# Cross-attention: row-normalization statistics moved from VectorE to ScalarE sums and a GpSimd reciprocal-root chain, with row normalization, refills and start-up loads reordered on ScalarE

A Trainium2 kernel in raw Bass, reviewed for correctness before it was run.

## The reference

~~~python
import numpy as np
import jax
import jax.numpy as jnp
def _softmax(x, axis=-1):
    return jax.nn.softmax(x, axis=axis)
def _gelu(x):
    return jax.nn.gelu(x, approximate=True)
def _silu(x):
    return jax.nn.silu(x)
def _sigmoid(x):
    return jax.nn.sigmoid(x)
def _layernorm(x, axis=-1, eps=1e-05):
    m = jnp.mean(x, axis=axis, keepdims=True)
    v = jnp.var(x, axis=axis, keepdims=True)
    return (x - m) / jnp.sqrt(v + eps)
def _scatter_add(tgt, idx, src, axis=0):
    return tgt.at[idx].add(src)
def _segment_sum(src, seg, n):
    return jax.ops.segment_sum(src, seg, n)
kernel_name = 'mk_perceiver_d1_seqx_r2_fffc05'
def setup_inputs(seed: int=0):
    np.random.seed(seed)
    _w = jnp.asarray
    def _rec_inputs():
        import jax
        import jax.numpy as jnp
        _rk = jax.random.key(seed)
        x = -7.109e-05 + 0.9999 * jax.random.normal(jax.random.fold_in(_rk, 1), (8, 64, 2048), jnp.float32)
        _lenS = 64 - jax.random.randint(jax.random.fold_in(_rk, 7), (8,), 0, max(1, 64 // 4) + 1, jnp.int32)
        _lenS2 = 1601 - jax.random.randint(jax.random.fold_in(_rk, 8), (8,), 0, max(1, 1601 // 4) + 1, jnp.int32)
        _ctx_4096P = jax.random.normal(jax.random.fold_in(_rk, 11), (8, 16, 2048), jnp.float32)
        _ctx_4096c = jax.random.dirichlet(jax.random.fold_in(_rk, 511), 0.3 * jnp.ones((16,), jnp.float32), (8, 1601))
        _ctx_4096t = jnp.einsum('bsk,bkd->bsd', _ctx_4096c, _ctx_4096P)
        _ctx_4096t = _ctx_4096t * jax.lax.rsqrt(jnp.mean(jnp.square(_ctx_4096t)) + 1e-12) * 0.953939
        ctx_4096 = -0.00010331 + 0.999899 * (_ctx_4096t + 0.3 * jax.random.normal(jax.random.fold_in(_rk, 611), (8, 1601, 2048), jnp.float32))
        return (x, ctx_4096)
    x, ctx_4096 = _rec_inputs()
    def _L0_xattn_setup():
        import jax, jax.numpy as jnp
        import numpy as np
        key = jax.random.key(seed)
        k1, k2 = jax.random.split(key)
        B, Lq, Lk, D = (16, 512, 1024, 2048)
        query = jax.random.normal(k1, (B, Lq, D), dtype=jnp.float32)
        key_t = jax.random.normal(k2, (B, Lk, D), dtype=jnp.float32)
        return {'query': query, 'key': key_t}
    _L0_xattn_all = _L0_xattn_setup()
    _L0_xattn_in = {k: v for k, v in _L0_xattn_all.items() if k in ()}
    del _L0_xattn_all
    def _L0_attn_setup():
        import jax, jax.numpy as jnp
        import numpy as np
        NUM_HEADS = 32
        NUM_KV_HEADS = 8
        HEAD_DIM = 128
        key = jax.random.key(seed)
        ks = jax.random.split(key, 5)
        B, S, H = (2, 1024, 2048)
        Dq = NUM_HEADS * HEAD_DIM
        Dkv = NUM_KV_HEADS * HEAD_DIM
        return {'hidden_states': jax.random.normal(ks[0], (B, S, H), jnp.float32), 'w_q': jax.random.normal(ks[1], (H, Dq), jnp.float32) * 0.02, 'w_k': jax.random.normal(ks[2], (H, Dkv), jnp.float32) * 0.02, 'w_v': jax.random.normal(ks[3], (H, Dkv), jnp.float32) * 0.02, 'w_o': jax.random.normal(ks[4], (Dq, H), jnp.float32) * 0.02}
    _L0_attn_all = _L0_attn_setup()
    _L0_attn_in = {k: v for k, v in _L0_attn_all.items() if k in ('w_q', 'w_k', 'w_v', 'w_o')}
    del _L0_attn_all
    def _L0_ffn_setup():
        import jax, jax.numpy as jnp
        import numpy as np
        IN_F = 2048
        OUT_F = 2048
        RANK = 8
        NUM_EXPERTS = 64
        TOP_K = 16
        ROUTER_DIM = 16
        ALPHA = 32
        SCALING = ALPHA / TOP_K
        BOTTLENECK = NUM_EXPERTS * RANK
        key = jax.random.key(seed)
        ks = jax.random.split(key, 5)
        x = jax.random.normal(ks[0], (4, 2048, IN_F), dtype=jnp.float32)
        bound_a = float(np.sqrt(6.0 / IN_F))
        A_w = jax.random.uniform(ks[1], (BOTTLENECK, IN_F), jnp.float32, -bound_a, bound_a)
        B_w = jax.random.normal(ks[2], (OUT_F, BOTTLENECK), dtype=jnp.float32) * 0.02
        Wq_w = jax.random.normal(ks[3], (ROUTER_DIM, IN_F), dtype=jnp.float32) * 0.02
        keys = jax.random.normal(ks[4], (NUM_EXPERTS, ROUTER_DIM), dtype=jnp.float32) * 0.01
        return {'x': x, 'A_w': A_w, 'B_w': B_w, 'Wq_w': Wq_w, 'keys': keys}
    _L0_ffn_all = _L0_ffn_setup()
    _L0_ffn_in = {k: v for k, v in _L0_ffn_all.items() if k in ('A_w', 'B_w', 'Wq_w', 'keys')}
    del _L0_ffn_all
    return {'x': x, 'ctx_4096': ctx_4096, 'L0_attn_w_q': _L0_attn_in['w_q'], 'L0_attn_w_k': _L0_attn_in['w_k'], 'L0_attn_w_v': _L0_attn_in['w_v'], 'L0_attn_w_o': _L0_attn_in['w_o'], 'L0_ffn_A_w': _L0_ffn_in['A_w'], 'L0_ffn_B_w': _L0_ffn_in['B_w'], 'L0_ffn_Wq_w': _L0_ffn_in['Wq_w'], 'L0_ffn_keys': _L0_ffn_in['keys']}
def reference(x, ctx_4096, L0_attn_w_q, L0_attn_w_k, L0_attn_w_v, L0_attn_w_o, L0_ffn_A_w, L0_ffn_B_w, L0_ffn_Wq_w, L0_ffn_keys):
    import jax
    import jax.numpy as jnp
    def _L0_xattn_ref(query, key):
        import jax, jax.numpy as jnp
        import numpy as np
        a = jnp.einsum('bqd,bkd->bqk', query, key)
        e = jax.nn.softmax(a, axis=-1)
        c = jnp.einsum('bqk,bkd->bqd', e, key)
        return c
    def _L0_attn_ref(hidden_states, w_q, w_k, w_v, w_o):
        import jax, jax.numpy as jnp
        import numpy as np
        NUM_HEADS = 32
        NUM_KV_HEADS = 8
        HEAD_DIM = 128
        B, S, _ = hidden_states.shape
        Hq, Hkv, D = (NUM_HEADS, NUM_KV_HEADS, HEAD_DIM)
        g = Hq // Hkv
        scale = D ** (-0.5)
        q = (hidden_states @ w_q).reshape(B, S, Hkv, g, D)
        k = (hidden_states @ w_k).reshape(B, S, Hkv, D)
        v = (hidden_states @ w_v).reshape(B, S, Hkv, D)
        scores = jnp.einsum('bqhgd,bkhd->bhgqk', q, k) * scale
        causal = jnp.tril(jnp.ones((S, S), dtype=bool))
        scores = jnp.where(causal, scores, -jnp.inf)
        probs = jax.nn.softmax(scores.astype(jnp.float32), axis=-1).astype(q.dtype)
        attn = jnp.einsum('bhgqk,bkhd->bqhgd', probs, v)
        attn = attn.reshape(B, S, Hq * D)
        return attn @ w_o
    def _L0_ffn_ref(x, A_w, B_w, Wq_w, keys):
        import jax, jax.numpy as jnp
        import numpy as np
        IN_F = 2048
        OUT_F = 2048
        RANK = 8
        NUM_EXPERTS = 64
        TOP_K = 16
        ROUTER_DIM = 16
        ALPHA = 32
        SCALING = ALPHA / TOP_K
        BOTTLENECK = NUM_EXPERTS * RANK
        q = jnp.einsum('bsd,rd->bsr', x, Wq_w)
        scores = jnp.einsum('bsr,er->bse', q, keys)
        top_vals, top_idx = jax.lax.top_k(scores, TOP_K)
        top_w = jax.nn.softmax(top_vals, axis=-1)
        gate = jnp.sum(jax.nn.one_hot(top_idx, NUM_EXPERTS, dtype=top_w.dtype) * top_w[..., None], axis=-2)
        z = jnp.einsum('bsd,nd->bsn', x, A_w)
        z = z.reshape(*z.shape[:-1], NUM_EXPERTS, RANK)
        z_gated = (z * gate[..., None]).reshape(*z.shape[:-2], BOTTLENECK)
        out = jnp.einsum('bsn,on->bso', z_gated, B_w) * SCALING
        return out
    x = x + _L0_xattn_ref(_layernorm(x, axis=-1), ctx_4096)
    x = x + _L0_attn_ref(_layernorm(x, axis=-1), L0_attn_w_q, L0_attn_w_k, L0_attn_w_v, L0_attn_w_o)
    x = x + _L0_ffn_ref(_layernorm(x, axis=-1), L0_ffn_A_w, L0_ffn_B_w, L0_ffn_Wq_w, L0_ffn_keys)
    return x
_drawn_inputs = setup_inputs
def setup_inputs(seed=0):
    import zlib
    import numpy as np
    out = dict(_drawn_inputs(seed))
    spreads = {}
    factors = {}
    for name, (base, spread) in spreads.items():
        noise = np.random.default_rng([zlib.crc32(name.encode()), seed]).standard_normal(out[name].shape)
        drawn = base * np.exp(spread * noise) if base else spread * noise
        out[name] = jnp.asarray(drawn.astype(out[name].dtype))
    for name, factor in factors.items():
        out[name] = (out[name] * factor).astype(out[name].dtype)
    return out
~~~

## The kernel before

This version passed the check below.

Parts that the change does not touch are left out, as marked.

~~~python
import concourse.bass as bass
from concourse import mybir
from contextlib import ExitStack
from dataclasses import dataclass
F32 = mybir.dt.float32
F32R = mybir.dt.float32r
I32 = mybir.dt.int32
ALU = mybir.AluOpType
ACT = mybir.ActivationFunctionType
AX = mybir.AxisListType
P = 128
B, LQ, D = 8, 64, 2048
LK = 1601
DC = D // P
NCOL = D // 512
EPS = 1e-5
ROWS = B * LQ
RT = ROWS // P
FREE_AT = 16512 + 384
DECODER_AT = FREE_AT + 4 * RT * D
SMALL_AT = DECODER_AT + 112 * 1024
IDENT_AT = DECODER_AT + 170 * 1024
ROWS_HOME = [FREE_AT + 8192, FREE_AT + 16384, FREE_AT + 90112, FREE_AT]
AHEAD_HOME = [FREE_AT + 8192, FREE_AT + 16384, SMALL_AT]
HALVES, SIDES = 2, 2
STAGES = HALVES * B
SQ = 32
UNIT = 13
UNITS = SIDES * STAGES
PLACES = 5
BLOCKS = [UNIT, UNIT - 1]
COLS = [SQ * n for n in BLOCKS]
KEY0 = [0, SIDES * COLS[0]]
LEFT_KEY = LK - 1
assert SIDES * (COLS[0] + COLS[1]) == LEFT_KEY
SIDE_COLS = SQ * UNIT
PIECES = (0, 6, UNIT)
NPIECE = len(PIECES) - 1
EVENTS = NPIECE + 1
LEFT_BLOCK = UNIT - 1
QUADRANTS = P // SQ
WRAP = SQ * (QUADRANTS - 1)
LEFT_AT = COLS[1] + WRAP
QUEUE_QUADS = ((0, 1), (2, 3))
CHUNKS_ALL = DC * STAGES
KT_SLOTS = 5
LEAD = 4
E_GROUPS = [range(4 * g, min(4 * g + 4, UNIT)) for g in range(4)]
PRODUCTS = [[(0, j) for j in range(BLOCKS[0])] + [(1, j) for j in range(BLOCKS[0])],
         [(0, j) for j in range(UNIT)] + [(1, j) for j in range(BLOCKS[1])]]
E_BANKS = (6, 7, None, 6)
Q_BANKS = (7, 6)
TMP = 3
A_OPS, B_OPS = QUADRANTS, SIDES * QUADRANTS
BATCH_OPS = A_OPS + B_OPS
DRAIN_FILL = 36
TILES_OUT = RT - 1
# ... lines 58 to 87 left out
def kernel_program(nc, x, ctx, w_q, w_k, w_v, w_o, a_w, b_w, wq_w, keys, out):
    x1 = nc.dram_tensor("x1_scratch", (ROWS, D), F32, kind="Internal").ap()
    x1_norm = nc.dram_tensor("x1_norm_scratch", ((RT - 1) * P, D), F32, kind="Internal").ap()
    stack = ExitStack()
    with stack:
        row_bn = stack.enter_context(nc.sbuf_tensor("row_bn", [P, RT, NCOL, 6], F32))
        ps = stack.enter_context(nc.psum_tensor("ps", [P, 8, 512], F32))
        ident = nc.alloc_sbuf_tensor_at("ident", [P, P], F32, offset=IDENT_AT)
        ident_ready = stack.enter_context(nc.semaphore("ident_ready"))
# ... lines 97 to 141 left out
def cross_attention(nc, stack, x_rows, ctx, x1, x1_norm, ps, ident, ident_ready, x1_tiles, x1_ahead, row_bn,
                    raw_at, small_end):
    here = [raw_at]
    def sb(name, shape, dt=F32):
        size = 4
        for n in shape[1:]:
# ... lines 148 to 151 left out
    def sem(name):
        return stack.enter_context(nc.semaphore(name))
# ... lines 154 to 156 left out
    q_t = sb("xa_q_t", [P, DC, P])
    kt = sb("xa_kt", [P, KT_SLOTS, SIDES * SIDE_COLS])
    xs = [x_even, sb("xa_x1", [P, D])]
    e_t = sb("xa_e_t", [P, UNIT, P])
    acc = sb("xa_acc", [P, D])
    tmp = sb("xa_tmp", [P, TMP, 512])
    expo = sb("xa_expo", [P, 512])
    mx = sb("xa_mx", [P, 1])
    mx_other = sb("xa_mx_other", [P, 1])
    m = sb("xa_m", [P, HALVES])
    neg = sb("xa_neg", [P, HALVES])
    row_sum = sb("xa_row_sum", [P, HALVES])
    alpha = sb("xa_alpha", [P, 1])
    sums = sb("xa_sums", [P, 1])
    sums_other = sb("xa_sums_other", [P, 1])
    total = sb("xa_total", [P, 1])
    g_b = sb("xa_g_b", [P, 1])
    g_a = sb("xa_g_a", [P, 1])
    bn = sb("xa_bn", [P, NCOL, 6])
    mv = sb("xa_mv", [P, 2])
    rs = sb("xa_rs", [P, 5])
    assert here[0] <= small_end
    raw_in = [[sem(f"xa_raw_in{p}{g}") for g in range(NPIECE)] for p in range(PLACES)]
    left_clear = sem("xa_left_clear")
    x_in = [sem(f"xa_x_in{n}") for n in range(2)]
    ln_ready = sem("xa_ln_ready")
    xn_ready = sem("xa_xn_ready")
    q_done = sem("xa_q_done")
    q_out = sem("xa_q_out")
    kt_ready = sem("xa_kt_ready")
    kt_used = [sem(f"xa_kt_used{a}") for a in range(SIDES)]
    neg_ready = sem("xa_neg_ready")
    e_ready = sem("xa_e_ready")
    et_done = sem("xa_et_done")
    et_out = sem("xa_et_out")
    pv_done = [[sem(f"xa_pv_done{i}{h}") for h in range(SIDES)] for i in range(QUADRANTS)]
    pv_out = sem("xa_pv_out")
    alpha_ready = sem("xa_alpha_ready")
    g_ready = sem("xa_g_ready")
    own_added = sem("xa_own_added")
    tmp_in = sem("xa_tmp_in")
    pool_op = sem("xa_pool_op")
    finished = sem("xa_finished")
    out_ready = sem("xa_out_ready")
    out_norm = sem("xa_out_norm")
    x1_stored = sem("xa_x1_stored")
    norm_stored = sem("xa_norm_stored")
    ahead_in = [sem(f"xa_ahead_in{r}") for r in range(RT - 1)]
# ... lines 205 to 249 left out
    def cross_sync(sp, aside):
        def load_rows(t):
            sp.dma_start(xs[t % 2][:], x_rows[t * P:(t + 1) * P, :]).then_inc(x_in[t % 2], 16)
        load_rows(0)
        for u in range(PLACES):
# ... lines 255 to 258 left out
        for s in range(STAGES - 1):
            if s >= 5 and (s - 5) % 4 == 0:
                t = (s - 5) // 4
                sp.wait_ge(out_norm, t + 1)
                sp.dma_start(x1_norm[t * P:(t + 1) * P, :], xs[t % 2][:]).then_inc(norm_stored, 16)
            for g in range(NPIECE):
                u = SIDES * s + PLACES
# ... lines 266 to 268 left out
                if g == 0 and s >= 4 and s % 4 == 0:
                    t = s // 4 - 1
                    sp.wait_ge(pool_op, BATCH_OPS * (2 * t + 2))
                    sp.dma_start(x1[t * P:(t + 1) * P, :], xs[t % 2][:]).then_inc(x1_stored, 16)
            if s >= 5 and (s - 5) % 4 == 0 and s < 10:
                sp.wait_ge(norm_stored, 16 * ((s - 5) // 4 + 1))
                load_rows((s - 5) // 4 + 2)
            if SIDES * s + 1 + PLACES < UNITS:
                products(sp, s)
                load_unit_piece(sp, 0, SIDES * s + 1 + PLACES, NPIECE - 1)
            if s == STAGES - 3:
                products(sp, s)
                aside(sp, 0)
        products(sp, STAGES - 2)
        sp.wait_ge(pool_op, BATCH_OPS * (B - 1))
        sp.dma_start(x1_tiles[RT - 1][0:LQ, :], xs[1][0:LQ, :]).then_inc(sixth_in, 16)
        sp.wait_ge(norm_stored, 16 * TILES_OUT)
        for r in range(2):
            sp.dma_start(x1_ahead[r][:], x1_norm[r * P:(r + 1) * P, :]).then_inc(ahead_in[r], 16)
        aside(sp, 1)
        both(sp, CHUNKS_ALL)
        sp.dma_start(x1_ahead[2][:], x1_norm[2 * P:3 * P, :]).then_inc(ahead_in[2], 16)
    def cross_scalar(act, aside):
        def normalize_rows(t):
            act.wait_ge(ln_ready, t + 1)
            act.activation(xn[:].rearrange("p (c i r) -> p i c r", i=QUADRANTS, r=SQ),
                           xs[t % 2][:].rearrange("p (i c r) -> p i c r", i=QUADRANTS, r=SQ), ACT.Identity,
                           bias=rs[:, 4:5], scale=rs[:, 0:1]).then_inc(xn_ready, 1)
        def queries_out(b):
            for k in range(2):
                act.wait_ge(q_done, 2 * b + k + 1)
                act.activation(q_t[:, 8 * k:8 * k + 8, own(b)], ps[:, Q_BANKS[k], :].rearrange("p (c q) -> p c q", q=LQ),
                               ACT.Copy).then_inc(q_out, 1)
        def exponentials(s):
            x, n = s % HALVES, COLS[s % HALVES]
            bank = s_bank(s)
            act.wait_ge(neg_ready, s + 1)
            act.activation(expo[:, 0:n], bank[:, 0:n], ACT.Exp, bias=neg[:, x:x + 1], accum_out=row_sum[:, x:x + 1])
            ins = act.activation(expo[:, n:n + WRAP], bank[:, 0:WRAP], ACT.Exp, bias=neg[:, x:x + 1])
            if x == 1:
                ins = act.activation(expo[0:LQ, LEFT_AT:LEFT_AT + 1], bank[0:LQ, n:n + 1], ACT.Exp, bias=neg[0:LQ, 1:2])
            ins.then_inc(e_ready, 1)
            if x == 1:
                act.activation(alpha[:], m[:, 0:1], ACT.Exp, bias=neg[:, 1:2]).then_inc(alpha_ready, 1)
        def probs_out(s):
            for g, js in enumerate(E_GROUPS):
                bank = s_bank(s) if E_BANKS[g] is None else ps[:, E_BANKS[g], :]
                act.wait_ge(et_done, len(E_GROUPS) * s + g + 1)
                act.activation(e_t[:, js.start:js.stop, :], bank[:, 0:P * len(js)].rearrange("p (j q) -> p j q", q=P),
                               ACT.Copy).then_inc(et_out, 1)
        def slot_free(n):
            if n >= TMP:
                act.wait_ge(pool_op, n - TMP + 1)
        def refill(s, g):
            u = SIDES * s + PLACES
            if u < UNITS:
                products(act, s, g)
                load_unit_piece(act, 1, u, g)
        def refill_whole(s):
            u = SIDES * s + 1 + PLACES
            if u < UNITS:
                products(act, s)
                load_unit_piece(act, 1, u, NPIECE - 1)
        def first_half_moved(b):
            for g in range(NPIECE):
                refill(HALVES * b + 1, g)
            act.wait_ge(g_ready, b + 1)
            for k in range(A_OPS):
                slot_free(tmp_no(b, k))
                act.activation(tmp_slot(b, k), acc[part_of(b, k), column(column_of(k))], ACT.Identity,
                               scale=g_a[part_of(b, k), :]).then_inc(tmp_in, 1)
        def evacuate(s):
            b, x = divmod(s, HALVES)
            if x == 0:
                for g in range(NPIECE):
                    refill(s, g)
            refill_whole(s)
            products(act, s)
            for i in range(QUADRANTS):
                if x == 0:
                    act.activation(acc[:, column(i)], ps[:, i, :], ACT.Copy).then_inc(pv_out, 1)
                    continue
                for k in (A_OPS + 2 * i, A_OPS + 2 * i + 1):
                    slot_free(tmp_no(b, k))
                    act.activation(tmp_slot(b, k), ps[part_of(b, k), i, :], ACT.Identity,
                                   scale=g_b[part_of(b, k), :]).then_inc(tmp_in, 1)
        def last_moved():
            b = B - 1
            products(act, STAGES - 1)
            for i in range(QUADRANTS):
                if i < TMP:
                    slot_free(tmp_no(b, A_OPS + i))
                else:
                    act.wait_ge(finished, i - TMP + 1)
                act.activation(tmp_slot(b, A_OPS + i), ps[other(b), i, :], ACT.Identity,
                               scale=g_b[other(b), :]).then_inc(tmp_in, 1)
        for u in range(PLACES):
            for g in pieces_of(u):
                load_unit_piece(act, 1, u, g)
        normalize_rows(0)
        queries_out(0)
        for s in range(STAGES):
            b, x = divmod(s, HALVES)
            exponentials(s)
            probs_out(s)
            if x == 1:
                first_half_moved(b)
            if s == STAGES - 2:
                aside(act, 0)
            if s % 4 == 2 and s < STAGES - 2:
                normalize_rows(s // 4 + 1)
            if s < STAGES - 1:
                evacuate(s)
            else:
                last_moved()
            if x == 0 and b + 1 < B:
                queries_out(b + 1)
            if s >= 4 and s % 4 == 0:
                t = s // 4 - 1
                act.wait_ge(out_ready, t + 1)
                act.wait_ge(x1_stored, 16 * (t + 1))
                act.activation(xs[t % 2][:], xs[t % 2][:], ACT.Identity, bias=rs[:, 4:5],
                               scale=rs[:, 0:1]).then_inc(out_norm, 1)
            if s == STAGES - 2:
                aside(act, 1)
    def cross_gpsimd(pool, aside):
        at = UNIT * place(2) + LEFT_BLOCK
        pool.memset(raw[:, at, :], 0.0).then_inc(left_clear, 1)
        for b in range(B):
            if b == B - 1:
                for n in range(2):
                    aside(pool, n)
            elif b == 0:
                pool.wait_ge(left_clear, 1)
            x = x_tile(b)
            for k in range(BATCH_OPS if b < B - 1 else A_OPS):
                i, n = column_of(k), tmp_no(b, k)
                if k < A_OPS:
                    pool.wait_ge(own_added, A_OPS * b + k + 1)
                pool.wait_ge(tmp_in, n + 1)
                if k == 0 and b:
                    pool.wait_ge(pool_op, n)
                elif k >= A_OPS:
                    pool.wait_ge(pool_op, n if (k - A_OPS) % SIDES else tmp_no(b, i) + 1)
                pool.tensor_tensor(x[own(b), column(i)], x[own(b), column(i)], tmp_slot(b, k), ALU.add).then_inc(pool_op, 1)
    def cross_vector(dve):
        links = [0]
        def link(ins):
            ins.then_inc(chain, 1)
            links[0] += 1
            dve.wait_ge(chain, links[0])
        def layernorm(t, ready):
            for c in range(NCOL):
                ins = dve.bn_stats(bn[:, c, :], xs[t % 2][:, column(c)])
            link(ins)
            link(dve.bn_aggr(mv[:], bn[:]))
            for ins in rsqrt_steps(dve, rs, mv[:, 1:2]):
                link(ins)
            dve.tensor_scalar(rs[:, 4:5], mv[:, 0:1], rs[:, 0:1], -1.0, ALU.mult, ALU.mult).then_inc(ready, 1)
        def rows_in(t):
            dve.wait_ge(x_in[t % 2], 16 * (t // 2 + 1))
            if t:
                dve.wait_ge(out_norm if t > 1 else xn_ready, t - 1 if t > 1 else 1)
            layernorm(t, ln_ready)
        def rows_out(t):
            dve.wait_ge(pool_op, BATCH_OPS * (2 * t + 2))
            dve.wait_ge(xn_ready, t + 2)
            layernorm(t, out_ready)
        def transpose_chunk(n):
            s, c = divmod(n, DC)
            x, nb = s % HALVES, BLOCKS[s % HALVES]
            us = [SIDES * s + a for a in range(SIDES)]
            if c == 0:
                for u in us:
                    for g in range(NPIECE):
                        dve.wait_ge(raw_in[place(u)][g], piece_loads(u, g))
            if n >= KT_SLOTS:
                both(dve, n - KT_SLOTS + 1)
            slot = kt[:, n % KT_SLOTS, :]
            part = slice(SQ * c, SQ * (c + 1))
            at = [UNIT * place(u) for u in us]
            if at[1] == at[0] + UNIT:
                k = UNIT + nb
                dve.transpose(slot[:, 0:SQ * k].rearrange("p (k r) -> p k r", r=SQ),
                              raw[:, at[0]:at[0] + k, part]).then_inc(kt_ready, 1)
                return
            for a, k in ((0, UNIT), (1, nb)):
                ins = dve.transpose(slot[:, a * SIDE_COLS:a * SIDE_COLS + SQ * k].rearrange("p (k r) -> p k r", r=SQ),
                                    raw[:, at[a]:at[a] + k, part])
            ins.then_inc(kt_ready, 1)
        def maxima(s):
# ... lines 460 to 470 left out
            else:
                link(dve.tensor_scalar(m[:, 1:2], mx[:], mx_other[:], m[:, 0:1], ALU.max, ALU.max))
            dve.tensor_scalar(neg[:, x:x + 1], m[:, x:x + 1], -1.0, None, ALU.mult).then_inc(neg_ready, 1)
        def totals(b):
            if b:
                dve.wait_ge(pool_op, BATCH_OPS * b)
            dve.wait_ge(e_ready, HALVES * b + 2)
            dve.wait_ge(alpha_ready, b + 1)
# ... lines 479 to 481 left out
                ins = dve.tensor_copy(sums_other[side(a), :], sums[side(1 - a), :])
            link(ins)
            link(dve.tensor_scalar(total[:], sums[:], sums_other[:], None, ALU.add))
            link(dve.reciprocal(g_b[:], total[:]))
            dve.tensor_scalar(g_a[:], g_b[:], alpha[:], None, ALU.mult).then_inc(g_ready, 1)
            dve.wait_ge(g_ready, b + 1)
            dve.wait_ge(pv_out, QUADRANTS * (b + 1))
            o, x = own(b), x_tile(b)
            for i in range(A_OPS):
                dve.scalar_tensor_tensor(out=x[o, column(i)], in0=acc[o, column(i)], scalar=g_a[o, :],
                                         in1=x[o, column(i)], op0=ALU.mult, op1=ALU.add).then_inc(own_added, 1)
        def last_finish(i):
            o, x, rows = own(B - 1), x_tile(B - 1), x1_tiles[RT - 1]
            link(dve.scalar_tensor_tensor(out=rows[o, column(i)], in0=ps[o, i, :], scalar=g_b[o, :],
                                          in1=x[o, column(i)], op0=ALU.mult, op1=ALU.add))
            dve.wait_ge(tmp_in, tmp_no(B - 1, A_OPS + i) + 1)
            dve.tensor_tensor(rows[o, column(i)], rows[o, column(i)], tmp_slot(B - 1, A_OPS + i), ALU.add).then_inc(finished, 1)
            dve.wait_ge(finished, i + 1)
            ins = dve.bn_stats(row_bn[:, RT - 1, i, :], rows[:, column(i)])
            if i == NCOL - 1:
                link(ins)
        rows_in(0)
        for n in range(CHUNKS_ALL + KT_SLOTS):
            s = n // DC - 1
            if s >= 0 and n % DC == KT_SLOTS - 1:
                maxima(s)
            if s >= 0 and n % DC == LEAD + KT_SLOTS:
                if s % 2:
                    totals(s // 2)
                if s % 4 == 2 and s < STAGES - 2:
                    rows_in(s // 4 + 1)
                if s >= 4 and s % 4 == 0:
                    rows_out(s // 4 - 1)
            if n < CHUNKS_ALL:
                transpose_chunk(n)
        totals(B - 1)
        products(dve, STAGES - 1)
        dve.wait_ge(pool_op, BATCH_OPS * (B - 1) + A_OPS)
        dve.wait_ge(sixth_in, 16)
        for i in range(NCOL):
            last_finish(i)
    def cross_tensor(pe):
        pe.wait_ge(ident_ready, 2)
        def queries(b):
            rows = own(b)
            pe.wait_ge(xn_ready, b // 2 + 1)
            for c in range(DC):
                k = c // 8
                if b and c % 8 == 0:
                    pe.wait_ge(et_out, len(E_GROUPS) * (HALVES * (b - 1)) + (2 if k == 0 else 4))
                out = ps[:, Q_BANKS[k], c % 8 * LQ:(c % 8 + 1) * LQ]
                ins = pe.transpose(out, xn[rows, c * P:(c + 1) * P], ident[rows, rows])
                if c % 8 == 7:
                    ins.then_inc(q_done, 1)
# ... lines 536 to 568 left out
        def bank_free(s, i):
# ... lines 570 to 572 left out
            else:
                pe.wait_ge(tmp_in, tmp_no(b, A_OPS + 2 * i + 1) + 1)
        def values(s):
            x = s % HALVES
# ... lines 577 to 612 left out
QUADS = DC // 4
NORM_T = RT * QUADS
# ... lines 615 to 622 left out
FIRST_ORDER = first_order()
FIRST_BANK = {(0, 0): 4, (0, 1): 5, (0, 2): 6, (0, 3): 3, (1, 0): 7, (1, 1): 1, (1, 2): 2, (1, 3): 4}
# ... lines 625 to 632 left out
GROUPS, HG, HD = 8, 4, 128
SCALE = HD ** -0.5
PROJ = ["k", "q0", "v", "q1", "q2", "q3"]
NP = len(PROJ)
NI = NP + NCOL
UNIT_SM = 2 * RT * 2
ENDING_WO = [0, 1, 3, 2]
HALF_D = D // 2
PARTS = 7
WO_HALVES = 2 * PARTS
EARLY_P = 4
TURN_W = NP + 1 + WO_HALVES
TURN_BANKS = 2 * WO_HALVES
TURN_SUMS = 8
ADD0 = 3
A_OF = [0, 1, 2, 4, 3, 6, 5]
BANK_OF = ["x", "z", "y", "x", "y", "x", "x"]
BANKS = [{"x": 0, "y": 2, "z": 4}, {"x": 4, "y": 2, "z": 0}]
ROWS_OF = [0, 0, 1, 1, 1, 1, 0]
COLS_OF = [0, 0, 1, 0, 0, 1, 1]
FROM_RAW = {0: (0, 0), 1: (0, 1), 6: (1, 1)}
SPLIT_ORDER = list(range(PARTS))
PLACE_OF = [0, 1, 2, 0, 1, 2, 3]
HELD_BY = [(0, 3), (0, 4), (0, 5), (1, 0), (1, 1), (1, 2), (0, 6)]
EXPERTS, RANK, RD, TOP = 64, 8, 16, 16
NZ = EXPERTS * RANK
ZC = NZ // P
SCALING = 2.0
ITEMS = ZC + NCOL
WQ_LO, WQ_W = 32, 48
EARLY = 3 * P
KIB = 1024
# ... lines 665 to 669 left out
T_ORDER = transpose_order()
T_N = {v: n for n, v in enumerate(T_ORDER)}
T_BANKS = 3
def decoder(nc, stack, x1, w_q, w_k, w_v, w_o, a_w, b_w, wq_w, keys, ps, ident, ident_ready, rows, ahead, row_bn,
# ... lines 674 to 676 left out
    def sem(name):
        return stack.enter_context(nc.semaphore(name))
# ... lines 679 to 817 left out
    LAST = GROUPS - 1
    ALL_PROJ = NP * GROUPS
    RING_ITEMS = NP + NI * LAST
    RING_W = NP + TURN_W * (LAST - 1) + NI
    WO_BEFORE = TURN_BANKS * (LAST - 1) + NCOL * RT
# ... lines 823 to 882 left out
    def first_split(act, n):
        act.wait_ge(w_in[n], 16)
        act.activation(w_hi[:, n, :], raw[:, 1, :], ACT.Copy).then_inc(w_hi_done, 1)
    def decoder_sync(sp):
        w_k_v = w_k.rearrange("(c p) n -> p c n", p=P)
# ... lines 888 to 890 left out
        def turn(g):
# ... lines 892 to 904 left out
            for n, src in enumerate(srcs):
# ... lines 906 to 932 left out
                if isinstance(g, int) and g == 0 and n == 4:
                    sp.wait_ge(nt_done, NORM_T)
                    sp.wait_ge(over.stored, 16 * TILES_OUT)
                    for r in range(RT - 1):
                        sp.dma_start(rows[r][:], x1[r * P:(r + 1) * P, :]).then_inc(rows_in, 16)
            if isinstance(g, int) and g == 0:
                sp.wait_ge(w_lo_done, NP - 1)
# ... lines 940 to 1031 left out
    def decoder_scalar(act):
        def split(g, n):
# ... lines 1034 to 1036 left out
            else:
                act.wait_ge(wo_bank, banks0(g) + RT * (n - 1 - NP))
            act.activation(w_hi[:, n % 2, :], raw[:, n % 2, :], ACT.Copy).then_inc(w_hi_done, 1)
        def next_split(g, n):
            act.wait_ge(w_in[n], 8 * item0(g + 1) + 16)
            act.wait_ge(wo_bank, banks0(g) + 2 * (WO_HALVES - 2 + 2 * n))
            act.activation(w_hi[:, n, :], raw[:, n, :], ACT.Copy).then_inc(w_hi_done, 1)
        def split_between(g):
            act.wait_ge(w_in[0], 8 * (item0(g) + load_no(g, EARLY_P)) + 16)
            for k, p in enumerate((3, 4)):
                act.wait_ge(wo_bank, banks0(g) + 2 * p + 2)
                part = slice(k * HALF_D, (k + 1) * HALF_D)
                act.activation(w_hi[:, 0, part], raw[:, 0, part], ACT.Copy).then_inc(w_hi_done, 1)
            act.wait_ge(w_in[1], 8 * (item0(g) + load_no(g, EARLY_P)) + 16)
            act.wait_ge(wo_bank, banks0(g) + 2 * PARTS)
            act.activation(w_hi[:, 1, :], raw[:, 1, :], ACT.Copy).then_inc(w_hi_done, 1)
        def split_half(g, j, p):
            if p in FROM_RAW:
# ... lines 1055 to 1060 left out
            else:
                act.wait_ge(proj_done, NP * g + EARLY_P - 1 + 2 * j + PLACE_OF[p] // 2)
            act.activation(half_slot(w_hi, p), half_source(p), ACT.Copy).then_inc(w_hi_done, 1)
        def first_high(n):
            q, r = FIRST_ORDER[n]
            act.wait_ge(nt_done, n + 1)
            act.activation(h_at(h_hi, q, r), quad(ps, first_bank(q, r)), ACT.Copy).then_inc(nt_hi, 1)
        for n in range(2 * (RT - 1)):
            first_high(n)
        act.wait_ge(x1_ln_ready, 1)
        act.activation(normed[:, 1, 0:D // 2], rows[RT - 1][:, 0:D // 2], ACT.Identity, bias=shift[:, RT - 1:RT],
                       scale=rs_w[:, 0, RT - 1:RT]).then_inc(x1_norm_act, 1)
        for n in range(2 * (RT - 1), NORM_T):
            first_high(n)
# ... lines 1075 to 1077 left out
        def probs_t(g):
            act.wait_ge(pt_done, g)
            act.activation(p_t[:], ps_p, ACT.Copy).then_inc(pt_out, 1)
        def heads_out(g, half):
            for b2 in range(2):
                act.wait_ge(pv_done, 4 * (g - 1) + 2 * half + b2 + 1)
                act.activation(o_rows(o_hi, half, b2), o_ps(b2), ACT.Copy).then_inc(o_hi_done, 1)
        def heads_copy(g, half):
            for b2 in range(2):
                act.wait_ge(pv_done, 4 * (g - 1) + 2 * half + b2 + 1)
                act.activation(o_fresh(half, b2), o_ps(b2 - 4 * half), ACT.Copy).then_inc(o_copied, 1)
        def heads_high(g):
            act.wait_ge(o_sums, 4 * g)
            act.activation(a_hi[:, 0:4, :, :], a_o[:], ACT.Copy).then_inc(a_hi_done, 1)
            act.activation(a_hi[:, 4:6, :, :], a_s[:], ACT.Copy).then_inc(a_hi_done, 1)
            act.activation(a_hi[:, 6:7, :, :], a_t[:], ACT.Copy).then_inc(a_hi_done, 1)
        def projections(g):
            n_wo = kind(g)[1]
# ... lines 1096 to 1098 left out
            for n, what in enumerate(PROJ):
                act.wait_ge(proj_done, NP * g + n + 1)
                dst = {"k": k_t, "v": v_t}.get(what)
                dst = q_t[:, :, int(what[1]), :] if dst is None else dst[:].rearrange("p (b q) -> p b q", q=LQ)
                act.activation(dst, ps_mm[:, n % 2, :].rearrange("p (b q) -> p b q", q=LQ), ACT.Copy).then_inc(proj_out, 1)
                if n_wo and what == "k":
                    probs_t(g)
# ... lines 1106 to 1110 left out
                if what == "q1":
                    act.wait_ge(vt_done, g + 1)
                    act.activation(v[:], quad(ps_o, 0), ACT.Copy).then_inc(v_out, 1)
                if not n_wo and what == "k":
                    act.wait_ge(wq_done, 1)
                    act.wait_ge(wq_zero, 1)
                    act.activation(wq_t[:, 0:DC * WQ_W].rearrange("p (c r) -> p c r", r=WQ_W)[:, :, 0:RD],
                                   ps_wq[:, 0:DC * RD].rearrange("p (c r) -> p c r", r=RD), ACT.Copy)
                    act.activation(keys_t[:], ps_wq[0:RD, DC * RD:DC * RD + EXPERTS], ACT.Copy).then_inc(wq_hi, 1)
                if by_parts and n + 2 == EARLY_P - 1:
                    split(g, n + 2)
# ... lines 1122 to 1144 left out
        act.wait_ge(s_done, GROUPS)
        act.activation(fourth_hi[:], normed[:, 1, :], ACT.Copy).then_inc(fourth_hi_done, 1)
        split(LAST, NP + 3)
        split(LAST, NP + 4)
        act.wait_ge(w_in[1], 8 * RING_ITEMS + 16)
        act.wait_ge(proj_done, ALL_PROJ)
        act.activation(strip(h_hi), sixteen(raw[:, 1, :]), ACT.Copy).then_inc(w_hi_done, 1)
        heads_out(GROUPS, 0)
        heads_out(GROUPS, 1)
        act.wait_ge(third_in, 16)
        act.wait_ge(wo_bank, WO_BEFORE)
        act.activation(w_hi[:, 1, :], normed[:, 0, :], ACT.Copy).then_inc(third_hi_done, 1)
        def evacuate(what, m, q):
            n = T_N[what, m, q]
            act.wait_ge(t_done, n + 1)
            if what == "h":
                act.activation(h_slot(h_hi, QUADS * m + q), quad(ps_t, n % T_BANKS), ACT.Copy).then_inc(hi_done, 1)
            else:
                act.activation(item_slot(m)[0][:, q * 512:(q + 1) * 512], ps_t[:, n % T_BANKS, :], ACT.Copy).then_inc(hi_done, 1)
        def z_high(a):
            act.wait_ge(z_gated, a + 1)
            act.activation(z_hi[:, a, :], z[:, a % 2, :], ACT.Copy).then_inc(z_hi_done, 1)
        act.wait_ge(fourth_lo_done, 1)
        for q in range(4):
            evacuate("w", 0, q)
        for r in range(RT):
            act.wait_ge(ln_ready, r + 1)
            if r:
                act.wait_ge(t_done, T_N["h", r - 1, 1] + 1)
            act.activation(normed[:, 0, 0:D // 2], rows[r][:, 0:D // 2], ACT.Identity, bias=shift[:, r:r + 1],
                           scale=rs_w[:, 0, r:r + 1]).then_inc(norm_act, 1)
            for q in range(QUADS):
                evacuate("h", r, q)
        for q in range(3):
            evacuate("w", 1, q)
        act.wait_ge(q_done, 1)
        act.activation(q_half[:], ps_r[WQ_LO:WQ_LO + RD, 0, :], ACT.Copy).then_inc(q_half_out, 1)
        evacuate("w", 1, 3)
        act.wait_ge(sc_shifted, 1)
# ... lines 1184 to 1186 left out
        act.wait_ge(gt_done, 1)
        act.activation(gate_t[:], ps_r[0:EXPERTS, 2, :], ACT.Copy).then_inc(gt_out, 1)
        evacuate("w", 2, 2)
        for a in range(ZC):
            act.wait_ge(gx_done, a + 1)
            act.activation(gates[:, a, :], ps_r[:, a % 2, :], ACT.Copy).then_inc(gx_out, 1)
        z_high(0)
        evacuate("w", 2, 3)
# ... lines 1195 to 1200 left out
    def decoder_vector(dve):
# ... lines 1202 to 1208 left out
        dve.tensor_scalar(shift[:, RT - 1:RT], mv[:, RT - 1, 0:1], rs_w[:, 0, RT - 1:RT], -1.0,
                          ALU.mult, ALU.mult).then_inc(x1_ln_ready, 1)
        dve.tensor_scalar(normed[:, 1, D // 2:D], rows[RT - 1][:, D // 2:D], mv[:, RT - 1, 0:1], rs_w[:, 0, RT - 1:RT],
                          ALU.subtract, ALU.mult).then_inc(x1_norm_dve, 1)
        for n in range(NORM_T):
            q, r = n // RT, n % RT
# ... lines 1215 to 1218 left out
        SOFTMAX_LINKS = 4
        dve.wait_ge(mask_ready, 3)
        def softmax_shift(g):
            here = base + SOFTMAX_LINKS * (g - 1)
            dve.wait_ge(s_done, g)
            dve.scalar_tensor_tensor(out=s_sb[:], in0=ps_s, scalar=SCALE,
                                     in1=mask[:].unsqueeze(1).to_broadcast([P, UNIT_SM, LQ]),
                                     op0=ALU.mult, op1=ALU.add).then_inc(chain, 1)
            dve.wait_ge(chain, here + 1)
            dve.tensor_reduce(s_max[:], s_sb[:], AX.X, ALU.max).then_inc(chain, 1)
# ... lines 1229 to 1231 left out
        def softmax_scale(g):
            here = base + SOFTMAX_LINKS * (g - 1)
            dve.wait_ge(exp_done_sa, g)
            dve.tensor_reduce(s_sum[:], prob[:], AX.X, ALU.add).then_inc(chain, 1)
            dve.wait_ge(chain, here + 3)
            dve.reciprocal(s_inv[:], s_sum[:]).then_inc(chain, 1)
            dve.wait_ge(chain, here + 4)
            dve.tensor_tensor(prob[:], prob[:], s_inv[:].unsqueeze(2).to_broadcast([P, UNIT_SM, LQ]),
                              ALU.mult).then_inc(prob_ready, 1)
        def heads_low(g, half):
            for b2 in range(2):
# ... lines 1243 to 1245 left out
        def add_rows(g, n, r, c):
            dve.wait_ge(wo_bank, TURN_BANKS * (LAST - 1) + NCOL * RT * (g - LAST) + n + 1)
            part = rows[r][:, c * 512:(c + 1) * 512]
            dve.tensor_tensor(part, part, ps_mm[:, n % 2, :], ALU.add).then_inc(wo_added, 1)
        def head_sums(g):
            old = 4 * (g - 1)
# ... lines 1252 to 1254 left out
            s1 = quarter(a_t, 0)
            dve.tensor_tensor(s1, a21, a22, ALU.add).then_inc(o_sums, 1)
            dve.wait_ge(o_sums, old + 1)
            dve.tensor_tensor(s2, s1, a11, ALU.subtract).then_inc(o_sums, 1)
# ... lines 1259 to 1266 left out
        def weight_sum(g, j, p):
# ... lines 1268 to 1275 left out
            elif p == 3:
                dve.wait_ge(t_sums, sum_no(g, j, 2))
                dve.tensor_tensor(t2, t3, b11, ALU.add).then_inc(t_sums, 1)
            elif p == 4:
                dve.wait_ge(t_sums, sum_no(g, j, 3))
# ... lines 1281 to 1284 left out
        def add_part(g, i, r2):
# ... lines 1286 to 1291 left out
            part = rows[2 * ROWS_OF[p] + r2][:, c * 512:(c + 1) * 512]
            dve.tensor_tensor(part, part, ps[:, BANKS[j][BANK_OF[p]] + r2, :], ALU.add).then_inc(wo_added, 1)
        def turn(g):
            if isinstance(g, int) and g == 0:
# ... lines 1296 to 1298 left out
                dve.tensor_tensor(wq_t[:, 0:DC * WQ_W].rearrange("p (c r) -> p c r", r=WQ_W)[:, :, WQ_LO:WQ_LO + RD],
                                  ps_wq[:, 0:DC * RD].rearrange("p (c r) -> p c r", r=RD),
                                  wq_t[:, 0:DC * WQ_W].rearrange("p (c r) -> p c r", r=WQ_W)[:, :, 0:RD].bitcast(F32),
                                  ALU.subtract).then_inc(wq_ready, 1)
                dve.wait_ge(rows_in, 16 * (RT - 1))
                return
            softmax_shift(g)
# ... lines 1306 to 1327 left out
        def evacuate(what, m, q):
# ... lines 1329 to 1333 left out
            else:
                part = slice(q * 512, (q + 1) * 512)
                hi, lo = item_slot(m)
                dve.tensor_tensor(lo[:, part], ps_t[:, n % T_BANKS, :], hi[:, part].bitcast(F32),
                                  ALU.subtract).then_inc(lo_done, 1)
        def layernorm(r):
            for ins in row_rsqrt_steps(dve, row_bn, mv, rs_w, r):
                link(ins)
            dve.tensor_scalar(shift[:, r:r + 1], mv[:, r, 0:1], rs_w[:, 0, r:r + 1], -1.0,
                              ALU.mult, ALU.mult).then_inc(ln_ready, 1)
            if r:
                dve.wait_ge(t_done, T_N["h", r - 1, 3] + 1)
            dve.tensor_scalar(normed[:, 0, D // 2:D], rows[r][:, D // 2:D], mv[:, r, 0:1], rs_w[:, 0, r:r + 1],
                              ALU.subtract, ALU.mult).then_inc(norm_dve, 1)
        def gate_z(a):
            dve.wait_ge(z_done, a + 1)
            dve.wait_ge(gx_out, a + 1)
            if a >= 2:
                dve.wait_ge(z_lo_done, a - 1)
            dve.tensor_tensor(z[:, a % 2, :], ps_mm[:, a % 2, :], gates[:, a, :], ALU.mult).then_inc(z_gated, 1)
        heads_low(GROUPS, 1)
        dve.wait_ge(third_hi_done, 1)
# ... lines 1356 to 1374 left out
        dve.wait_ge(q_half_out, 1)
        dve.tensor_tensor(qr_t[:], ps_r[0:RD, 0, :], q_half[:], ALU.add).then_inc(q_ready, 1)
        evacuate("w", 1, 3)
        dve.wait_ge(sc_done, 1)
# ... lines 1379 to 1400 left out
        dve.tensor_tensor(gate[:], chosen[:], g_inv[:].unsqueeze(2).to_broadcast([P, RT, EXPERTS]),
                          ALU.mult).then_inc(gate_ready, 1)
        evacuate("w", 2, 0)
        evacuate("w", 2, 1)
# ... lines 1405 to 1725 left out
_INS = ['x', 'ctx_4096', 'L0_attn_w_q', 'L0_attn_w_k', 'L0_attn_w_v', 'L0_attn_w_o', 'L0_ffn_A_w', 'L0_ffn_B_w',
        'L0_ffn_Wq_w', 'L0_ffn_keys']
def kernel(**inputs):
# ... lines 1729 to 1733 left out
    for name in _INS:
        a = _np.ascontiguousarray(inputs[name])
        arrays[f"in_{name}"] = a
        args.append(nc.dram_tensor(f"in_{name}", a.shape, mybir.dt.from_np(a.dtype), kind="ExternalInput").ap())
    args.append(nc.dram_tensor("out_x", (B, LQ, D), F32, kind="ExternalOutput").ap())
# ... lines 1739 to 1742 left out
~~~

## The change

The change takes the layernorm statistics of input tiles 1 to 3 and of finished tiles 0 to 2 off VectorE, which is busy with the key transposes. ScalarE computes the sum and the centred sum of squares with `accum_out`, using `xn` or `acc` as scratch output. GpSimd turns them into scale and shift after its adds for each batch, with a bit-trick seed and three Newton steps. ScalarE's refills and first loads are interleaved with this work so that its waiting time is used.

~~~diff
--- before.py
+++ after.py
@@ -174,13 +174,16 @@
     g_a = sb("xa_g_a", [P, 1])
     bn = sb("xa_bn", [P, NCOL, 6])
     mv = sb("xa_mv", [P, 2])
     rs = sb("xa_rs", [P, 5])
+    st = sb("xa_st", [P, 3])
     assert here[0] <= small_end
     raw_in = [[sem(f"xa_raw_in{p}{g}") for g in range(NPIECE)] for p in range(PLACES)]
     left_clear = sem("xa_left_clear")
     x_in = [sem(f"xa_x_in{n}") for n in range(2)]
     ln_ready = sem("xa_ln_ready")
+    stats = sem("xa_stats")
+    rs_chain = sem("xa_rs_chain")
     xn_ready = sem("xa_xn_ready")
     q_done = sem("xa_q_done")
     q_out = sem("xa_q_out")
     kt_ready = sem("xa_kt_ready")
@@ -293,8 +296,15 @@
             act.wait_ge(ln_ready, t + 1)
             act.activation(xn[:].rearrange("p (c i r) -> p i c r", i=QUADRANTS, r=SQ),
                            xs[t % 2][:].rearrange("p (i c r) -> p i c r", i=QUADRANTS, r=SQ), ACT.Identity,
                            bias=rs[:, 4:5], scale=rs[:, 0:1]).then_inc(xn_ready, 1)
+        def sum_rows(t, junk):
+            act.activation(junk[:], xs[t % 2][:], ACT.Identity, accum_out=st[:, 0:1]).then_inc(stats, 1)
+        def squares_rows(t, junk, n):
+            act.wait_ge(stats, 3 * n + 1)
+            act.activation(st[:, 1:2], st[:, 0:1], ACT.Copy, scale=-1.0 / D).then_inc(stats, 1)
+            act.wait_ge(stats, 3 * n + 2)
+            act.activation(junk[:], xs[t % 2][:], ACT.Square, bias=st[:, 1:2], accum_out=st[:, 2:3]).then_inc(stats, 1)
         def queries_out(b):
             for k in range(2):
                 act.wait_ge(q_done, 2 * b + k + 1)
                 act.activation(q_t[:, 8 * k:8 * k + 8, own(b)], ps[:, Q_BANKS[k], :].rearrange("p (c q) -> p c q", q=LQ),
@@ -338,13 +348,12 @@
                 act.activation(tmp_slot(b, k), acc[part_of(b, k), column(column_of(k))], ACT.Identity,
                                scale=g_a[part_of(b, k), :]).then_inc(tmp_in, 1)
         def evacuate(s):
             b, x = divmod(s, HALVES)
-            if x == 0:
-                for g in range(NPIECE):
-                    refill(s, g)
             refill_whole(s)
             products(act, s)
+            if s >= 4 and s % 4 == 0:
+                act.wait_ge(stats, 3 * (s // 2))
             for i in range(QUADRANTS):
                 if x == 0:
                     act.activation(acc[:, column(i)], ps[:, i, :], ACT.Copy).then_inc(pv_out, 1)
                     continue
@@ -364,20 +373,32 @@
                                scale=g_b[other(b), :]).then_inc(tmp_in, 1)
         for u in range(PLACES):
             for g in pieces_of(u):
                 load_unit_piece(act, 1, u, g)
-        normalize_rows(0)
-        queries_out(0)
+            if u == 1:
+                normalize_rows(0)
+            elif u == 2:
+                queries_out(0)
         for s in range(STAGES):
             b, x = divmod(s, HALVES)
             exponentials(s)
             probs_out(s)
             if x == 1:
                 first_half_moved(b)
+            else:
+                refill(s, 0)
+                if s >= 4 and s % 4 == 0:
+                    act.wait_ge(pool_op, BATCH_OPS * (s // 2))
+                    act.wait_ge(own_added, A_OPS * (s // 2))
+                    sum_rows(s // 4 - 1, acc)
+                    refill(s, 1)
+                    squares_rows(s // 4 - 1, acc, s // 2 - 1)
+                else:
+                    if s % 4 == 2 and s < STAGES - 2:
+                        normalize_rows(s // 4 + 1)
+                    refill(s, 1)
             if s == STAGES - 2:
                 aside(act, 0)
-            if s % 4 == 2 and s < STAGES - 2:
-                normalize_rows(s // 4 + 1)
             if s < STAGES - 1:
                 evacuate(s)
             else:
                 last_moved()
@@ -388,11 +409,33 @@
                 act.wait_ge(out_ready, t + 1)
                 act.wait_ge(x1_stored, 16 * (t + 1))
                 act.activation(xs[t % 2][:], xs[t % 2][:], ACT.Identity, bias=rs[:, 4:5],
                                scale=rs[:, 0:1]).then_inc(out_norm, 1)
+            if s % 4 == 1 and s < STAGES - 4:
+                t = s // 4 + 1
+                act.wait_ge(x_in[t % 2], 16 * (t // 2 + 1))
+                if t > 1:
+                    act.wait_ge(out_norm, t - 1)
+                sum_rows(t, xn)
+                squares_rows(t, xn, s // 2)
             if s == STAGES - 2:
                 aside(act, 1)
     def cross_gpsimd(pool, aside):
+        steps = [0]
+        def step(ins):
+            ins.then_inc(rs_chain, 1)
+            steps[0] += 1
+            pool.wait_ge(rs_chain, steps[0])
+        def deviation(n, ready):
+            pool.wait_ge(stats, 3 * n + 3)
+            step(pool.tensor_scalar(rs[:, 1:2], st[:, 2:3], 1.0 / D, EPS, ALU.mult, ALU.add))
+            step(pool.tensor_scalar(rs[:, 2:3], rs[:, 1:2], -0.5, None, ALU.mult))
+            step(pool.tensor_scalar(rs[:, 0:1].bitcast(I32), rs[:, 1:2].bitcast(I32), -0.5, float(0x5f3759df), ALU.mult, ALU.add))
+            for _ in range(3):
+                step(pool.tensor_scalar(rs[:, 3:4], rs[:, 0:1], rs[:, 0:1], rs[:, 2:3], ALU.mult, ALU.mult))
+                step(pool.tensor_scalar(rs[:, 0:1], rs[:, 3:4], 1.5, rs[:, 0:1], ALU.add, ALU.mult))
+            pool.tensor_scalar(rs[:, 4:5], st[:, 1:2], rs[:, 0:1], None, ALU.mult).then_inc(ready, 1)
+            pool.wait_ge(ready, 1 + n // 2 + (ready is ln_ready))
         at = UNIT * place(2) + LEFT_BLOCK
         pool.memset(raw[:, at, :], 0.0).then_inc(left_clear, 1)
         for b in range(B):
             if b == B - 1:
@@ -410,8 +453,16 @@
                     pool.wait_ge(pool_op, n)
                 elif k >= A_OPS:
                     pool.wait_ge(pool_op, n if (k - A_OPS) % SIDES else tmp_no(b, i) + 1)
                 pool.tensor_tensor(x[own(b), column(i)], x[own(b), column(i)], tmp_slot(b, k), ALU.add).then_inc(pool_op, 1)
+            if b < B - 2:
+                pool.wait_ge(pool_op, BATCH_OPS * (b + 1))
+                if b % 2 == 0:
+                    pool.wait_ge(out_norm if b else xn_ready, b // 2 if b else 1)
+                    deviation(b, ln_ready)
+                else:
+                    pool.wait_ge(xn_ready, b // 2 + 2)
+                    deviation(b, out_ready)
     def cross_vector(dve):
         links = [0]
         def link(ins):
             ins.then_inc(chain, 1)
@@ -424,17 +475,8 @@
             link(dve.bn_aggr(mv[:], bn[:]))
             for ins in rsqrt_steps(dve, rs, mv[:, 1:2]):
                 link(ins)
             dve.tensor_scalar(rs[:, 4:5], mv[:, 0:1], rs[:, 0:1], -1.0, ALU.mult, ALU.mult).then_inc(ready, 1)
-        def rows_in(t):
-            dve.wait_ge(x_in[t % 2], 16 * (t // 2 + 1))
-            if t:
-                dve.wait_ge(out_norm if t > 1 else xn_ready, t - 1 if t > 1 else 1)
-            layernorm(t, ln_ready)
-        def rows_out(t):
-            dve.wait_ge(pool_op, BATCH_OPS * (2 * t + 2))
-            dve.wait_ge(xn_ready, t + 2)
-            layernorm(t, out_ready)
         def transpose_chunk(n):
             s, c = divmod(n, DC)
             x, nb = s % HALVES, BLOCKS[s % HALVES]
             us = [SIDES * s + a for a in range(SIDES)]
@@ -499,20 +541,17 @@
             dve.wait_ge(finished, i + 1)
             ins = dve.bn_stats(row_bn[:, RT - 1, i, :], rows[:, column(i)])
             if i == NCOL - 1:
                 link(ins)
-        rows_in(0)
+        dve.wait_ge(x_in[0], 16)
+        layernorm(0, ln_ready)
         for n in range(CHUNKS_ALL + KT_SLOTS):
             s = n // DC - 1
             if s >= 0 and n % DC == KT_SLOTS - 1:
                 maxima(s)
             if s >= 0 and n % DC == LEAD + KT_SLOTS:
                 if s % 2:
                     totals(s // 2)
-                if s % 4 == 2 and s < STAGES - 2:
-                    rows_in(s // 4 + 1)
-                if s >= 4 and s % 4 == 0:
-                    rows_out(s // 4 - 1)
             if n < CHUNKS_ALL:
                 transpose_chunk(n)
         totals(B - 1)
         products(dve, STAGES - 1)
~~~

## The check

The check is the build for the chip, then a run in the instruction-level simulator with its race detector on. The run must end, and the outputs must be finite and agree with the reference within bounds. The ways it can end:

A. it passes
B. a data race: two accesses to the same memory (SBUF, PSUM or DRAM) that nothing orders, a PSUM bank conflict among them
C. a semaphore race: a wait that different increments can meet, or an increment or clear that is not ordered with a wait and can change what the wait sees
D. deadlock or hang: instructions wait on each other for ever, whether the build finds the cycle, the simulator stops, or the run times out
E. NaN or inf turns up in an output or on the way
F. wrong values: finite, but they differ from the reference by more than the check allows
G. a read of memory that was never written or still holds another tile's data, or an access out of bounds
H. the build refuses the kernel: no space, an operand or instruction that the hardware rules do not allow, or a check of the builder such as low-precision accumulation
I. the chip stops the program with an error

## The review, before the run

**`stats` counts.** Each pass adds 3. ScalarE runs passes at s=1,4,5,8,9,12 with n=0,1,2,3,4,5 (`s // 2` on odd stages, `s // 2 - 1` on even ones). GpSimd consumes n=b for b=0..5 through `pool.wait_ge(stats, 3 * n + 3)`. In `evacuate`, `3 * (s // 2)` gives 6, 12, 18, which are the ends of passes 1, 3, 5. All agree.

**`ln_ready` / `out_ready`.** VectorE gives `ln_ready` its first count. GpSimd's own waits are then 2, 3, 4 on `ln_ready` and 1, 2, 3 on `out_ready`. They match `t + 1` on ScalarE. The two producers of `ln_ready` are ordered by `normalize_rows(0)`, then `xn_ready`, then GpSimd. Safe.

**`st`, reused every pass.** GpSimd last reads it in the instruction that increments `ready`. Before each next `sum_rows`, ScalarE has already waited on that count:
- `ln_ready` at s=2,6,10 precedes the passes at s=4,8,12.
- `out_ready` at the end of s=4,8 precedes those at s=5,9.

**`rs`, overwritten by GpSimd.** Even b waits for the previous reader with `xn_ready` 1 or `out_norm` 1, 2. Odd b waits for `xn_ready` 2, 3, 4. Every GpSimd step waits on `rs_chain`, so its read-after-write is closed.

**Scratch in `xn`.** The writes are at the ends of s=1,5,9. The PE reads of the old tile end with queries 1, 3, 5, whose `q_done` ScalarE awaited in `queries_out` at the ends of s=0,4,8. The next `normalize_rows` follows through `ln_ready`.

**Scratch in `acc`.** `own_added >= A_OPS * (s // 2)` covers VectorE's reads. `pool_op >= BATCH_OPS * (s // 2)` covers the reads that fed `tmp`. The `stats` wait in `evacuate` protects the next real contents.

**`xs` after the VectorE waits were removed.** ScalarE now waits for `x_in` at 16, 32, 32. VectorE's first touch of tile 1 is `totals(2)`, behind `e_ready >= 6`, which ScalarE raises in s=5 after its `x_in` wait in s=1. Tiles 2 and 3 follow the same pattern. The finished-tile pass reads only after all of that tile's GpSimd adds (24, 48, 72).

**Cycles between ScalarE, GpSimd and SP.**
- At s=2, `normalize_rows(1)` needs batch 0's twelve adds. Their inputs come from `first_half_moved(0)`, `evacuate(1)` and `totals(0)`, all earlier: `exponentials(2)` already needed VectorE past chunk 51.
- At s=5, `x_in[0] >= 32` needs SP past `products` of stage 5, which `evacuate(5)` has already awaited.
- `slot_free` for batch b+1 needs `deviation(b)`, whose inputs are always earlier in ScalarE's order.

**Least trusted place.** `normalize_rows` now stands behind `refill(s, 0)`, which waits for the first piece of PE's products of stage s. PE's `queries(b)` waits for `xn_ready`. If PE ran `queries(2)` before those products, the two would block each other. PE's main loop is not shown, and the `et_out` wait inside `queries` would be redundant after `values(s)`, which is a small warning. Against that, ScalarE runs `queries_out(b + 1)` only after `evacuate(s)`. The old code also prepared the rows in the very stage that consumes them, which fits queries placed after the products.

**Start-up.** ScalarE's loads for units 3 and 4 now follow `queries_out(0)`. That needs only tile 0, the identity and PE's first queries. Stage 0 uses units 0 and 1, so there is no cycle.

**Numerics.** `st[:, 1:2]` is minus the mean. The squares are centred, so there is no cancellation. `accum_out` overwrites, as the reused `row_sum` already relies on. The int32 seed on GpSimd goes through fp32, the Trainium skill's "GPSIMD Engine Reference" calling that the ordinary elementwise path. Three Newton steps reach fp32 accuracy.

**Build.** `st` adds 12 bytes per partition at the end of the allocation, so nothing else moves. The bound `small_end` is not shown. `ACT.Copy` with an immediate scale and int32 `tensor_scalar` on GpSimd are new forms in the visible code, but look legal.

Chances: A 73%, B 5%, C 2%, D 10%, E 1%, F 3%, G 1%, H 4%, I 1%.
Forecast: A

## The result

The version passed the check. It also gave the right result on a Trainium2 chip.

## An earlier try

An earlier version of this change failed with a data race:

~~~text
RaceCondition: Single-core race (core 0)
WRITE(xa_acc_64) without proper synchronization with prior op WRITE(xa_acc_64) which is Activation instruction #136, but this WRITE is only synchronized with Activation instructions through #135.
Prior Instruction I-1754 : ACT Activation wait:S[xa_stats]>=5 out=[dt.float32@xa_acc_64_set:[[2048, 128], [1, 2048]], dt.float32@xa_st_81_set+2:[[3, 128], [1, 1]]] in=[dt.float32@xa_x0_58_set:[[2048, 128], [1, 2048]], dt.float32@xa_st_81_set+1:[[3, 128], [1, 1]], 1, 0] func=ActivationFunctionType.Square  update:S[xa_stats]++1
Current Instruction I-1773 : ACT Activation wait:S[xa_pv_done31]>=15 out=[dt.float32@xa_acc_64_set:[[2048, 128], [1, 512]]] in=[dt.float32@ps_set:[[4096, 128], [1, 512]], 0, 1, 0] func=ActivationFunctionType.Copy  update:S[xa_pv_out]++1
~~~

From that version to this one:

~~~diff
--- before.py
+++ after.py
@@ -345,18 +345,20 @@
             act.wait_ge(g_ready, b + 1)
             for k in range(A_OPS):
                 slot_free(tmp_no(b, k))
                 act.activation(tmp_slot(b, k), acc[part_of(b, k), column(column_of(k))], ACT.Identity,
                                scale=g_a[part_of(b, k), :]).then_inc(tmp_in, 1)
         def evacuate(s):
             b, x = divmod(s, HALVES)
             refill_whole(s)
             products(act, s)
+            if s >= 4 and s % 4 == 0:
+                act.wait_ge(stats, 3 * (s // 2))
             for i in range(QUADRANTS):
                 if x == 0:
                     act.activation(acc[:, column(i)], ps[:, i, :], ACT.Copy).then_inc(pv_out, 1)
                     continue
                 for k in (A_OPS + 2 * i, A_OPS + 2 * i + 1):
                     slot_free(tmp_no(b, k))
                     act.activation(tmp_slot(b, k), ps[part_of(b, k), i, :], ACT.Identity,
                                    scale=g_b[part_of(b, k), :]).then_inc(tmp_in, 1)
         def last_moved():
~~~

## Which parts matter

Each of these was run through the same check:

- the change without its part at lines 414 to 436 (from `def cross_vector(dve):`) of the kernel before: deadlocked ("DeadlockException: Deadlock detected! / simulate(): machine quiescent with 6 timeline(s) still parked — deadlock: /   core 0 I-1460: parked on SemWait { wait: SyncWait { sync_type: semaphore, id: 114, ant_name: Some("xa_ln_ready"), wait_mode: sem_ge_imm, wait_value: Some(2), wait_reg: None }, receive_overhead_ns: 8 }")

## Why

**Scratch in `acc`, then real contents.** This is the place the evidence pins down best. At s = 4, 8 and 12 the Square of `squares_rows` writes junk over all of `acc`. `evacuate(s)` then writes `acc` with `act.activation(acc[:, column(i)], ps[:, i, :], ACT.Copy)`. Both writers are ScalarE, and the race detector does not take program order as completion.

In the earlier try the Square waited for `xa_stats` >= 5. The second wait is `3 * n + 2`, so n = 1. Only s = 4 gives that (`s // 2 - 1`). The next write to `acc` in ScalarE's order is `evacuate(4)`, i = 0, which reads bank 0. Its wait on `xa_pv_done31` comes from PE and says nothing about the Square, so it was synchronized only through #135 while the Square was #136.

The present line `act.wait_ge(stats, 3 * (s // 2))` asks for 6, the Square's own increment. At s = 8 and 12 it asks for 12 and 18, again the last increment of the pass. One less would be met by the `st` copy and leave the Square uncovered (not run).

**The same scratch use in `xn`.** No extra wait is needed here. `normalize_rows` waits for `ln_ready` at `t + 1`. GpSimd raises that only after `pool.wait_ge(stats, 3 * n + 3)`, so the Square has completed.

**A producer for every count.** VectorE now gives `ln_ready` only its first increment. The run without the part at lines 414 to 436 lacks GpSimd's `deviation` calls and keeps two helper definitions that nothing calls any longer.

In ScalarE's order the waiter is `normalize_rows(1)` in stage 2, after `refill(2, 0)`, waiting for 2. In GpSimd's order the second count comes after the adds of b = 0, from `deviation(0, ln_ready)`. With that call gone nothing raises it, and the run parked at `xa_ln_ready` with value 2. This is a missing producer, not a cycle. The other five parked timelines are not named.

**`st` and `rs`, shared by six passes.** Before each later pass ScalarE has waited on the `ln_ready` or `out_ready` count of the previous `deviation`, so `st` is free. GpSimd waits for `xn_ready` or `out_norm` before it overwrites `rs`. The order does not rest on those waits alone: before the pass whose `stats` count GpSimd awaits, ScalarE has itself waited for the same `out_norm` count, or for a `q_done` count that PE raises after its own wait on `xn_ready`. Dropping them was not run.

**Accumulator results read by the next activation.** The wait on `3 * n + 1` stands between the sum and the `st` copy, and `3 * n + 2` between that copy and the Square's bias. The Trainium skill's "VectorE: DVE Perf Modes" reports that a ScalarE accumulator output used as the next op's `scale` operand is read stale without a semaphore.

**Numerics.** The squares are centred with `bias=st[:, 1:2]`, which is minus the mean. The steps compute y·(1.5 − 0.5·v·y²) three times from the bit-trick seed.

**Not settled.** PE's main loop and `small_end` are not printed. The pass shows that the new refill order does not block and that the allocation fits, without showing the lines. Neither run shown tests the `rs` waits or the `acc` entry waits alone. No timing is shown.

## On a chip

For this version little is left open on correctness, since the result reports a right answer on a Trainium2 chip as well. The skill page on VectorE measures stale reads between consecutive operations on silicon, for VectorE and for a ScalarE accumulator output. The code places its `stats` waits against the latter, and its `rs_chain` waits order GpSimd's chain, which that page does not measure. The race detector also reports unordered accesses of one engine, as the earlier try shows. Whether the move saves time is answered by nothing shown.

## The review in hindsight

The forecast was right. The step that decided it was the count of `stats`: three increments per pass, passes n = 0 to 5, and `evacuate` waiting for "6, 12, 18, which are the ends of passes 1, 3, 5". That is exactly the wait whose absence made the earlier try race. The `ln_ready` count was also right, and the run without the `deviation` calls stopped at value 2, the first count the review gave to GpSimd.

The review stated the purpose of that wait in one sentence, "The `stats` wait in `evacuate` protects the next real contents". This was right, though it did not say why nothing else orders the two writes. The answer was in the code: both writes are ScalarE's, and the waits from PE do not depend on the Square.

It put its least trust in `normalize_rows` standing behind `refill(s, 0)`. That was a fair doubt, since PE's loop is left out, and its argument from the old order and from `queries_out` after `evacuate` proved consistent with the pass.

## What to carry to other kernels

When a live buffer is borrowed as junk output for a reduction, look for a wait between the junk write and the next real write, even when one engine makes both. Check that the value waited for cannot be reached before the junk write has completed, for example by the increment of the instruction before it. When the producer of a semaphore moves to another engine, list every count the consumers wait for and find the instruction that gives each one.
